# A change to a kernel

A Trainium2 kernel in raw Bass. Each change is traced through the code before it is run; then its result is given, and at the end why.

## The inputs

From the reference program:

~~~python
kernel_name = 'mk_seq_preln_d1_jaxref_r4_e4cb5b'
~~~

The reference program's inputs, by name, type and shape:

~~~text
L0_attn_x: float32 [8, 1024, 256]
L0_attn_ln1_g: float32 [256]
L0_attn_ln1_b: float32 [256]
L0_attn_ln2_g: float32 [256]
L0_attn_ln2_b: float32 [256]
L0_attn_Wr: float32 [256, 256]
L0_attn_Ww: float32 [256, 256]
L0_attn_Wk: float32 [256, 256]
L0_attn_Wv: float32 [256, 256]
L0_attn_Wo: float32 [256, 256]
L0_attn_time_decay: float32 [256]
L0_attn_time_first: float32 [256]
L0_attn_Wkey: float32 [1024, 256]
L0_attn_Wval: float32 [256, 1024]
L0_attn_Wrec: float32 [256, 256]
L0_ffn_expert_sel: float32 [32, 256]
L0_ffn_keys: float32 [32, 256, 128]
L0_ffn_values: float32 [32, 128, 256]
~~~

## The kernel

This version passes the check below. Parts that the changes do not touch are left out, as marked.

~~~python
from contextlib import ExitStack
import numpy as np
import concourse.bass as bass
from concourse import mybir
F32 = mybir.dt.float32
F32R = mybir.dt.float32r
BF16 = mybir.dt.bfloat16
U32 = mybir.dt.uint32
I32 = mybir.dt.int32
ALU = mybir.AluOpType
ACT = mybir.ActivationFunctionType
AX_X = mybir.AxisListType.X
P = 128
LN_EPS = 1e-5
WKV_EPS = 1e-8
B, S, D, F = 8, 1024, 256, 1024
E, DE, TOPK = 32, 128, 4
# ... lines 18 to 21 left out
KD = D // P
KF = F // P
assert S == 2 * TILE and D == 256
ROW = D + TOPK
BLOCK = 256
SUB = BLOCK // P
# ... lines 28 to 33 left out
RING = 8
UNIT = P
EARLY = ((N - TILE) * TOPK - E * (UNIT - 1)) // UNIT // (SUB * RING) * RING
UNITS = -(-((N * TOPK - E) // UNIT + E) // (SUB * RING)) * SUB * RING
NSTEPS = UNITS // SUB
NBLOCKS = UNITS
OUT_ROWS = N * TOPK
W = KD * DE + D
# ... lines 42 to 46 left out
HEAD = SUB * RING
assert FILL_SP == FILLS * FILL_RINGS and HEAD <= EARLY * SUB
LIST_ENDS, PLANNED = 1, 2
LATE_Y = RING // 2 * SUB * D
EXPERT_WORDS = RING * SUB * D + RING // 2 * SUB * (2 * KD * DE + ROW + 2 * KD * P + 2 * P) + SUB * TOPK + RING * SUB
# ... lines 52 to 58 left out
def after(eng, sem, count):
    if isinstance(count, int) and count <= 0:
        return
    eng.wait_ge(sem, count)
def program(nc, x, w_time, w_out, w_rec, w_key, w_val, ln_params, decay_in, sel_in, expert_in,
            consts_in, out, lists, expert_rows, residual):
    with ExitStack() as whole:
# ... lines 66 to 78 left out
        HALF = E * W * 4
# ... lines 80 to 82 left out
        values_hi = nc.alloc_sbuf_tensor_at("values_hi", [P, E, D], F32R, offset=arena_at + HALF - E * D * 4)
        experts_lo = nc.alloc_sbuf_tensor_at("experts_lo", [P, E, W], F32R, offset=arena_at + HALF)
# ... lines 85 to 89 left out
        plan_expert = keep("plan_expert", [P, UNITS], I32)
# ... lines 91 to 103 left out
        sent = [sem(f"sent_{r}") for r in range(RING)]
        y_done = sem("y_done")
        with ExitStack() as experts:
            running = expert_phase(nc, experts, sem, locals())
# ... lines 108 to 134 left out
def load_resid(eng, resid, residual, loaded, n):
    groups = slice(n * RESID_PIECE, (n + 1) * RESID_PIECE)
    eng.dma_start(resid[:, groups, :], residual[n * RESID_PIECE * P:(n + 1) * RESID_PIECE * P, :]
                  .rearrange("(g p) d -> p g d", p=P)).then_inc(loaded, 16)
def mix_phase(nc, mix, sem, g):
# ... lines 140 to 144 left out
    values_hi, experts_lo, experts_raw = g["values_hi"], g["experts_lo"], g["experts_raw"]
    plan_ready, resid, resid_loaded = g["plan_ready"], g["resid"], g["resid_loaded"]
    plan_read = g["plan_read"]
    plan_expert, plan_row, plan_mark, fill_row = (g[n] for n in ("plan_expert", "plan_row", "plan_mark",
# ... lines 149 to 257 left out
    ps = mix.enter_context(nc.psum_tensor("ps", [P, 8, 512], F32))
    TR, PR, VAL, MISC = 0, 2, 4, 6
# ... lines 260 to 286 left out
    def settled_on(eng, s, count):
        if isinstance(count, int):
            eng.wait_ge(s, count)
        else:
            with eng.register() as value:
                eng.reg_mov(value, count)
                eng.wait_ge(setup_v, 1)
                eng.wait_ge(s, value)
    def landed(eng, sems, p, pair, back, each=1):
        after(eng, sems[(p - back) % 2], 16 * each * (pair + (p - back) // 2 + 1))
# ... lines 297 to 310 left out
    def part(n):
        return slice(n * PART, (n + 1) * PART)
    def on_sync(sp):
# ... lines 314 to 323 left out
        def step(t, p, pair):
            has_t, has_u, has_v, has_next, _ = stages(t)
            if has_next:
                after(sp, xx_ready, t)
                sp.dma_start(x_sb[:, 1 - p], x[bass.ds((t + 1) * TILE, TILE), :]
                             .rearrange("(j p) d -> p j d", p=P)).then_inc(x_loaded[1 - p], 16)
            if has_v:
                after(sp, x1_ready, t - 1)
                sp.dma_start(residual[bass.ds((t - 2) * TILE, TILE), :]
# ... lines 333 to 346 left out
    def on_tensor(pe):
        def transposes(dst, src, k, ready):
            for j in range(J):
                mm = pe.transpose(ps[:, dst + k, j * P:(j + 1) * P], src[:, j, k * P:(k + 1) * P], ident)
            mm.then_inc(ready, 1)
        def passes(bank, w_parts, x_parts, n_k, ready):
# ... lines 353 to 355 left out
            for k in range(n_k):
                for w, m in ((w_hi, x_hi), (w_hi, x_lo), (w_lo, x_hi)):
                    mm = pe.matmul(bank, w(k), m(k), start=n == 0, stop=n == last)
                    n += 1
            mm.then_inc(ready, 1)
        def t1(tile, q):
            after(pe, xn1_ready, tile + 1)
            after(pe, xn2t_ready, 2 * tile - 2)
            after(pe, eg_exp, tile - 2)
            for k in range(KD):
                transposes(TR, xn1[:, q], k, t1_ready)
        def step(t, p, pair):
# ... lines 368 to 370 left out
            def second_transposes():
                if has_u:
                    for j in range(J):
                        pe.wait_ge(xn2_ready, J * U + j + 1)
                        for k in range(KD):
                            mm = pe.transpose(ps[:, TR + k, j * P:(j + 1) * P], xn2[:, j, k * P:(k + 1) * P], ident)
                            if j == J - 1:
                                mm.then_inc(t2_ready, 1)
            def branch_transposes():
                if has_v:
# ... lines 381 to 383 left out
                    for j in range(J):
                        for m in range(KD):
                            at = (j % 2) * D + m * P
                            mm = pe.transpose(ps[:, MISC + j // 2, at:at + P], th_c[:, m, j * P:(j + 1) * P], ident)
                    mm.then_inc(cmt_ready, 1)
            if isinstance(t, int) and t == 0:
                pe.wait_ge(loaded["ln"], 16)
                pe.wait_ge(loaded["t"], 16)
                for m in range(8):
# ... lines 393 to 395 left out
                    for k in range(KD):
                        mm = pe.matmul(ps[:, MISC, m:m + 1], raw_t[:, m // 2, k, (m % 2) * P:(m % 2 + 1) * P],
                                       ln[:, 1, k:k + 1], start=k == 0, stop=k == KD - 1)
                mm.then_inc(bias_done, 1)
                pe.wait_ge(split_lo, 1)
            if has_t:
                for m in range(8):
                    if m == 0:
                        after(pe, xn1t_ready, 2 * t + 2)
                        after(pe, kr_ready, KF * (t - 1) - 1)
                        after(pe, rank_used, t - 2)
                    elif m == 1:
                        after(pe, kr_ready, KF * (t - 1))
# ... lines 409 to 416 left out
                    c = slice((m % 2) * P, (m % 2 + 1) * P)
# ... lines 418 to 423 left out
            if isinstance(t, int) and t == 0:
# ... lines 425 to 430 left out
                for m in range(KD):
                    for k in range(KD):
                        mm = pe.matmul(ps[:, MISC + 1, D + KF + m:D + KF + m + 1],
                                       raw_r[:, k, m * P:(m + 1) * P], ln[:, 3, k:k + 1],
                                       start=k == 0, stop=k == KD - 1)
                mm.then_inc(bias_done, 1)
            def key(m):
# ... lines 438 to 441 left out
                if m < 2:
                    if has_t:
                        pe.wait_ge(ku_ready, 2 * t + m + 1)
                    elif m == 0:
                        after(pe, kr_ready, KF * U - 1)
                        pe.wait_ge(rank_used, V)
                    else:
                        after(pe, kr_ready, KF * U)
# ... lines 450 to 457 left out
            if has_v:
                after(pe, x3_ready, V + 1)
# ... lines 460 to 465 left out
            if has_u:
# ... lines 467 to 469 left out
                after(pe, x1_ready, U)
                for m in range(KD):
                    c = slice(m * P, (m + 1) * P)
                    passes(ps[:, MISC + m, :], (lambda k: wr_hi[:, k, c], lambda k: wr_lo[:, k, c]),
                           (lambda k: xn2t_hi[:, k, :], lambda k: xn2t_lo[:, k, :]), KD, rec_ready)
            if has_v:
# ... lines 476 to 480 left out
                for j in range(J):
                    for k in range(KD):
                        mm = pe.matmul(ps[:, TR, j * E:(j + 1) * E], x3t[:, k, j * P:(j + 1) * P],
                                       sel[:, k, :], start=k == 0, stop=k == KD - 1)
                mm.then_inc(logits_ready, 1)
            if has_next:
                t1(t + 1, 1 - p)
            def ranks():
# ... lines 489 to 493 left out
                for j in range(J + 1):
                    cols = ps[:, PR, j * E:(j + 1) * E]
                    for i in range(j):
                        mm = pe.matmul(cols, ones_bf[:], mask[:, i, :], start=i == 0,
                                       stop=j == J and i == j - 1)
                    if j < J:
                        mm = pe.matmul(cols, tri_bf[:], mask[:, j, :], start=j == 0, stop=True)
                mm.then_inc(rank_ready, 1)
            def outputs():
# ... lines 503 to 507 left out
                for j in range(J):
                    bank = ps[:, MISC + j // 2, (j % 2) * D:(j % 2 + 1) * D]
                    c = slice(j * P, (j + 1) * P)
                    for k in range(KD):
                        pe.matmul(bank, y_hi[:, k, c], wo_hi[:, k, :], start=k == 0, stop=False)
                        pe.matmul(bank, y_hi[:, k, c], wo_lo[:, k, :], start=False, stop=False)
                        mm = pe.matmul(bank, y_lo[:, k, c], wo_hi[:, k, :], start=False, stop=k == KD - 1)
                mm.then_inc(o_ready, 1)
            if has_u:
# ... lines 517 to 522 left out
                for f in range(KF):
# ... lines 524 to 528 left out
                    for m in range(KD):
                        bank = ps[:, VAL + m, :]
                        c = slice(m * P, (m + 1) * P)
# ... lines 532 to 536 left out
                    for m in range(KD):
                        mm = pe.matmul(ps[:, VAL + m, :], wv_hi[:, f, m * P:(m + 1) * P], k_lo[:, f, :],
                                       start=False, stop=f == KF - 1, skip_group_check=True)
                mm.then_inc(val_ready, 1)
# ... lines 541 to 545 left out
    def plan_sums(pe):
        pe.wait_ge(plan_counts, 1)
        for n, lhs in enumerate((ones_bf[0:PARTS, :], spread[:, 0, :])):
# ... lines 549 to 552 left out
    def on_scalar(act):
        def hi1(tile):
            for k in range(KD):
                act.wait_ge(t1_ready, 2 * tile + k + 1)
                act.activation(xn1t_hi[:, k, :], ps[:, TR + k, :], ACT.Copy).then_inc(hi1_ready, 1)
# ... lines 558 to 563 left out
        def step(t, p, pair):
# ... lines 565 to 567 left out
            if isinstance(t, int) and t == 0:
# ... lines 569 to 580 left out
                act.activation(wo_hi[:], raw_o[:], ACT.Copy).then_inc(split_hi, 1)
# ... lines 582 to 591 left out
            if has_u:
# ... lines 593 to 596 left out
                for k in range(KD):
                    act.wait_ge(t2_ready, 2 * U + k + 1)
                    act.activation(xn2t_hi[:, k, :], ps[:, TR + k, :], ACT.Copy).then_inc(hi2_ready, 1)
# ... lines 600 to 611 left out
            def square(m):
                if has_u:
                    act.wait_ge(kr_ready, KF * U + m + 1)
                    after(act, klo_ready, KF * U + m + 1 - KRING)
                    act.activation(ksq[:, m % KRING, :], kr[:, m % KRING, :], ACT.Square).then_inc(ksq_ready, 1)
                    act.activation(k_hi[:, m, :], kr[:, m % KRING, :], ACT.Square).then_inc(khi_ready, 1)
            def exponentials():
                if has_v:
                    act.wait_ge(logits_ready, V + 1)
                    after(act, mask_ready, V)
# ... lines 622 to 644 left out
            if has_v:
                for k in range(KD):
                    act.wait_ge(t3_ready, 2 * V + k + 1)
                    act.activation(x3t[:, k, :], ps[:, VAL + k, :], ACT.Copy).then_inc(x3t_ready, 1)
# ... lines 649 to 651 left out
            if has_next:
                after(act, xp_ready, t)
# ... lines 654 to 669 left out
            if has_t:
                for m in range(KD):
                    act.wait_ge(yprod_ready, 2 * t + m + 1)
                    act.activation(y_hi[:, m, :], th_r[:, m, :], ACT.Copy).then_inc(yhi_ready, 1)
            square(6)
            square(7)
            if isinstance(t, int) and t == 0:
                for n, (hi, raw) in enumerate(((wk_hi, raw_k), (wr_hi, raw_r), (wv_hi, raw_v))):
                    act.wait_ge(folded, n + 1)
                    act.activation(hi[:], raw[:], ACT.Copy).then_inc(split_hi, 1)
        def round_experts(first, end):
            act.wait_ge(val_ready, NT)
            for n in range(first, end):
                act.wait_ge(experts_loaded[n], 16)
                act.activation(values_hi[:, part(n), :], experts_raw[:, part(n), KD * DE:],
                               ACT.Copy).then_inc(experts_rounded, 1)
# ... lines 686 to 689 left out
    def on_vector(dve):
        def settled(s, n):
            settled_on(dve, s, n)
        def ln_stats(n, src, tile):
            after(dve, rs_ready[n], tile)
# ... lines 695 to 711 left out
        def split_experts(first, end):
            for n in range(first, end):
                dve.wait_ge(experts_rounded, n + 1)
                dve.tensor_tensor(experts_lo[:, part(n), KD * DE:], experts_raw[:, part(n), KD * DE:],
                                  values_hi[:, part(n), :].bitcast(F32),
# ... lines 717 to 723 left out
        def step(t, p, pair):
# ... lines 725 to 771 left out
            if has_u:
                dve.wait_ge(o_ready, U + 1)
                landed(dve, x1_stored, p, pair, 3)
                after(dve, x3_ready, U - 1)
# ... lines 776 to 877 left out
        def route(t, p, pair, V):
# ... lines 879 to 890 left out
            dve.tensor_copy(gates[:, bass.ds(V * J, J), :], top8[:, :, 0:TOPK])
# ... lines 892 to 899 left out
            after(dve, placed_ready, V)
# ... lines 901 to 978 left out
        def plan_head():
# ... lines 980 to 987 left out
            dve.tensor_copy(plan_expert[:, 0:HEAD], slot_f[:])
# ... lines 989 to 995 left out
        def plan_begin(dve):
# ... lines 997 to 1005 left out
            for c, row in enumerate((units_upto, offset, full_late)):
# ... lines 1007 to 1021 left out
        def plan_experts(dve):
            dve.wait_ge(plan_read, 1)
            dve.tensor_scalar(plan_mark[:, HEAD:UNITS], pe_[:], 1.0, float(SPACED), ALU.add, ALU.mult)
            dve.tensor_scalar(plan_expert[:, HEAD:UNITS], pe_[:], float(E - 1), None, ALU.min)
# ... lines 1026 to 1037 left out
    def on_gpsimd(pool):
        def ln_scale(n, tile):
            settled_on(pool, mv_ready[n], tile + 1)
# ... lines 1041 to 1050 left out
        def ln0_scale(tile, q):
            s = ln_step[0]
            settled_on(pool, mv_ready[0], tile + 1)
# ... lines 1054 to 1061 left out
            settled_on(pool, s, L0 * tile + 4)
# ... lines 1063 to 1065 left out
            pool.wait_ge(s, L0 * tile + 6)
            after(pool, xp_ready, tile - 1)
            pool.tensor_tensor(ratio[:, q, :], ln_a[:, 0, :], ln_d[:], ALU.mult)
            pool.tensor_tensor(rs[:, 0, :], ln_b[:], ln_d[:], ALU.mult).then_inc(s, 1)
            pool.wait_ge(s, L0 * tile + 7)
            pool.tensor_tensor(shift_n[:, 0, :], minus_mean[:, 0, :], rs[:, 0, :],
                               ALU.mult).then_inc(rs_ready[0], 1)
        def split(n, hi, lo, raw):
            pool.wait_ge(split_hi, n + 3)
            pool.tensor_tensor(lo[:], raw[:], hi[:].bitcast(F32), ALU.subtract).then_inc(split_rest, 1)
        def scatter(t, q, first, last):
            if not stages(t)[4]:
                return
            if first == 0:
                if isinstance(t, int) and t == NT + 2:
                    pool.wait_ge(area_cleared, 16 * (LIST_ROWS - OVERFLOW) // UNIT)
                settled_on(pool, slot_ready, t - 2)
            for n in range(first, last):
                pool.indirect_dma_start(
                    lists, bass.IndirectOffsetOnAxis(ap=slot[:, q, n:n + 1], axis=0),
                    rows[q][:, n // TOPK, :], None).then_inc(
                        last_scattered if isinstance(t, int) and t == NT + 2 else scattered[q], 16)
        def step(t, p, pair):
            has_t, has_u, has_v, has_next, _ = stages(t)
            U, V = t - 1, t - 2
            if isinstance(t, int) and t == 0:
                ln0_scale(t, 0)
            opening, closing, ending = (isinstance(t, int) and t == n for n in (NT - 1, NT, NT + 1))
            def places(tile):
                pool.wait_ge(place_ready, tile + 1)
                pool.tensor_tensor(chosen[:].rearrange("p (j k) e -> p j k e", j=J),
                                   chosen[:].rearrange("p (j k) e -> p j k e", j=J),
                                   place[:].unsqueeze(2).broadcast_to([P, J, TOPK, E]),
                                   ALU.mult).then_inc(placed_ready, 1)
            if has_u:
                ln_scale(1, U)
                if isinstance(t, int) and U == 0:
                    split(1, wr_hi, wr_lo, raw_r)
                    split(2, wv_hi, wv_lo, raw_v)
            if closing:
                places(V - 1)
            ahead = 5 if ending else 2
            scatter(t, 1 - p, 0, ahead)
            if has_u:
                pool.wait_ge(xn2_ready, J * (U + 1))
                pool.tensor_tensor(xp[:, 1 - p], xp[:, 1 - p], x_sb[:, 1 - p], ALU.add).then_inc(xx_ready, 1)
            if has_v:
                if not isinstance(V, int) or V > 0:
                    settled_on(pool, x3_ready, V)
                ln_scale(2, V)
            scatter(t, 1 - p, ahead, 6)
            if has_next:
                ln0_scale(t + 1, 1 - p)
            scatter(t, 1 - p, 6, 8)
            if has_t:
                for m in range(KD):
                    pool.wait_ge(thn_ready, 2 * t + m + 1)
                    pool.wait_ge(rden_ready, 2 * t + m + 1)
                    pool.tensor_tensor(th_r[:, m, :], th_r[:, m, :], u[:, m, :],
                                       ALU.mult).then_inc(yprod_ready, 1)
            scatter(t, 1 - p, 8, 16)
            if isinstance(t, int) and t == 0:
                split(0, wk_hi, wk_lo, raw_k)
            if has_v and not opening and not (isinstance(V, int) and V == NT - 1):
                places(V)
        run(pool, step)
    return on_sync, on_tensor, on_scalar, on_vector, on_gpsimd, plan_sums, plan
def expert_phase(nc, scope, sem, g):
    ident, plan_ready = g["ident"], g["plan_ready"]
    plan_expert, plan_row, plan_mark = g["plan_expert"], g["plan_row"], g["plan_mark"]
    lists, expert_rows = g["lists"], g["expert_rows"]
    scattered, last_scattered, filled, area_cleared, experts_split = (
        g[n] for n in ("scattered", "last_scattered", "filled", "area_cleared", "experts_split"))
    fill_row, zeros = g["fill_row"], g["zeros"]
    resid, residual, resid_loaded = g["resid"], g["residual"], g["resid_loaded"]
    def sb(name, shape, dt=F32):
        return scope.enter_context(nc.sbuf_tensor(name, shape, dt))
    def sems(name, n):
        return [sem(f"{name}_{i}") for i in range(n)]
    values_hi, experts_lo, experts_raw = g["values_hi"], g["experts_lo"], g["experts_raw"]
    plan_read, (plan_sums, plan) = g["plan_read"], g["mixing"][5:]
    SLOTS = RING // 2
    K_LAG, H_LAG, Y_LAG = 1, 2, 4
    HBANKS, YBANKS = 2, 2
    assert nc.sbuf_base == g["experts_at"]
    y = sb("y", [P, RING, SUB, D])
    keys = sb("keys", [P, SLOTS, SUB, 2, KD * DE], F32R)
    xr = sb("xr", [P, SLOTS, SUB, ROW])
    xt_hi, xt_lo = (sb(f"xt_{h}", [P, SLOTS, KD, BLOCK], F32R) for h in ("hi", "lo"))
    h_hi, h_lo = (sb(f"h_{h}", [P, SLOTS, BLOCK], F32R) for h in ("hi", "lo"))
    mark = sb("mark", [P, SUB, TOPK])
    dest = sb("dest", [P, RING, SUB], U32)
    assert nc.sbuf_base <= g["experts_end"]
    ps = scope.enter_context(nc.psum_tensor("ps2", [P, 8, 512], F32))
    XT, H, Y = 0, SLOTS, SLOTS + HBANKS
    rows_loaded = sems("rows_loaded", SLOTS)
    sent, y_done = g["sent"], g["y_done"]
    (xt_done, keyhi_ready, keylo_ready, h_done, xhi_ready, x_ready, hhi_ready, h_ready, ycopy_ready, mark_ready,
     dest_ready) = (sem(n) for n in ("xt_done keyhi_ready keylo_ready h_done xhi_ready x_ready hhi_ready "
                                     "h_ready ycopy_ready mark_ready dest_ready").split())
    def loop(eng, step, drain=0):
        with eng.Fori(1, NSTEPS // RING) as ring:
            for r in range(RING):
                step(RING * ring + r, r, ring)
        for i in range(NSTEPS, NSTEPS + drain):
            step(i, i % RING, i // RING)
    def raw_keys(e):
        return experts_raw[:, bass.ds(e, 1), 0:KD * DE].rearrange("p a w -> p (a w)")
    def of_units(eng, table, step, top):
        _, values = nc.values_load_multi_w_load_instructions(
            table[0:1, bass.ds(step * SUB, SUB)], engines=(eng.engine,), min_val=0, max_val=top,
            skip_runtime_bounds_check_because="make_plan writes all of the table, bounded, ahead of plan_ready")
        return values
    def enters(i):
        return not isinstance(i, int) or i < NSTEPS
    def lagging(i, lag):
        return not isinstance(i, int) or lag <= i < NSTEPS + lag
    def settled_on(eng, s, n, also=None):
        if isinstance(n, int):
            eng.wait_ge(s, n)
            if also:
                eng.wait_ge(also, n)
        else:
            with eng.register() as value:
                eng.reg_mov(value, n)
                eng.wait_ge(plan_ready, 1)
                eng.wait_ge(s, value)
                if also:
                    eng.wait_ge(also, value)
    def fill(eng, first):
        _, at = nc.values_load_multi_w_load_instructions(
            fill_row[0:1, first:first + FILLS], engines=(eng.engine,), min_val=0, max_val=OVERFLOW - UNIT)
        for row in at:
            eng.dma_start(lists[bass.ds(row, UNIT), :], zeros[:]).then_inc(filled, 16)
    def on_sync(sp):
        def step(i, r, ring):
            at = of_units(sp, plan_row, i, LIST_ROWS - UNIT)
            after(sp, x_ready, i - SLOTS + 1)
            for s, row in enumerate(at):
                sp.dma_start(xr[:, r % SLOTS, s, :], lists[bass.ds(row, UNIT), :]
                             ).then_inc(rows_loaded[r % SLOTS], 16)
        sp.wait_ge(plan_ready, LIST_ENDS)
        sp.wait_ge(scattered[0], 16 * NT // 2 * J * TOPK)
        sp.wait_ge(scattered[1], 16 * (NT // 2 - 1) * J * TOPK)
        for i in range(FILL_RINGS * RING):
            if i == RING:
                sp.wait_ge(plan_ready, PLANNED)
            step(i, i % RING, i // RING)
            if i % RING == RING - 1:
                fill(sp, i // RING * FILLS)
        with sp.Fori(FILL_RINGS, EARLY // RING) as ring:
            for r in range(RING):
                step(RING * ring + r, r, ring)
        sp.wait_ge(last_scattered, 16 * J * TOPK)
        sp.wait_ge(filled, 16 * E)
        sp.wait_ge(area_cleared, 16 * (LIST_ROWS - OVERFLOW) // UNIT)
# ... lines 1222 to 1228 stand in the diff
        def step(i, r, ring):
            if enters(i):
                pe.wait_ge(rows_loaded[r % SLOTS], 16 * SUB * (2 * ring + r // SLOTS + 1))
                for k in range(KD):
                    for s in range(SUB):
# ... lines 1234 to 1253 stand in the diff
                pe.wait_ge(x_ready, b + 1)
                after(pe, h_ready, b - HBANKS + 1)
                for s in range(SUB):
                    c = slice(s * P, (s + 1) * P)
                    n = 0
                    for k in range(KD):
                        for half, m in ((0, xt_hi), (0, xt_lo), (1, xt_hi)):
                            mm = pe.matmul(ps[:, H + q % HBANKS, c],
                                           keys[:, q, s, half, k * DE:(k + 1) * DE],
# ... lines 1263 to 1268 stand in the diff
                plan_sums(pe)
            if i == Y_LAG:
                pe.wait_ge(plan_read, 1)
                pe.wait_ge(experts_split, LOADS)
            step(i, i, 0)
        pe.wait_ge(plan_ready, PLANNED)
        loop(pe, step, drain=Y_LAG)
    def on_scalar(act):
        ends = []
        def step(i, r, ring):
            fills = isinstance(i, int) and i < FILL_RINGS * RING
            if fills and r == 0:
                e = FILL_SP + i // RING * FILLS
                _, ends[:] = nc.values_load_multi_w_load_instructions(
                    fill_row[0:1, e:e + FILLS], engines=(act.engine,), min_val=0, max_val=OVERFLOW - UNIT)
            if enters(i):
                q = r % SLOTS
                act.wait_ge(xt_done, i + 1)
# ... lines 1287 to 1302 stand in the diff
                    ins = act.activation(keys[:, q, s, 0, :], raw_keys(e), ACT.Copy)
                ins.then_inc(keyhi_ready, 1)
            if fills and r % (RING // FILLS) == 1:
                act.dma_start(lists[bass.ds(ends[r // (RING // FILLS)], UNIT), :], zeros[:]).then_inc(filled, 16)
        act.wait_ge(plan_ready, LIST_ENDS)
        for i in range(FILL_RINGS * RING):
            if i == RING:
                act.wait_ge(plan_ready, PLANNED)
            step(i, i % RING, i // RING)
        with act.Fori(FILL_RINGS, NSTEPS // RING) as ring:
            for r in range(RING):
                step(RING * ring + r, r, ring)
        for i in range(NSTEPS, NSTEPS + Y_LAG):
            step(i, i % RING, i // RING)
    def on_vector(dve):
        expert = {}
        def step(i, r, ring):
            if lagging(i, K_LAG):
                b, q = i - K_LAG, (r - K_LAG) % SLOTS
                if r == 0:
                    expert[b % RING if isinstance(b, int) else RING - 1] = of_units(dve, plan_expert, b, E - 1)
                dve.wait_ge(keyhi_ready, b + 1)
                for s, e in enumerate(expert[(r - K_LAG) % RING]):
                    ins = dve.tensor_tensor(keys[:, q, s, 1, :], raw_keys(e), keys[:, q, s, 0, :].bitcast(F32),
                                            ALU.subtract)
                ins.then_inc(keylo_ready, 1)
# ... lines 1329 to 1335 stand in the diff
                dve.wait_ge(xhi_ready, i + 1)
                dve.tensor_tensor(xt_lo[:, q].rearrange("p k b -> p (k b)"), ps[:, XT + q, :],
                                  xt_hi[:, q].rearrange("p k b -> p (k b)").bitcast(F32),
                                  ALU.subtract).then_inc(x_ready, 1)
                if r < RING - 1:
                    expert[r] = of_units(dve, plan_expert, i, E - 1)
            if lagging(i, H_LAG):
                b, q = i - H_LAG, (r - H_LAG) % SLOTS
                dve.wait_ge(hhi_ready, b + 1)
                dve.scalar_tensor_tensor(h_lo[:, q, :], ps[:, H + q % HBANKS, 0:BLOCK], 0.0,
                                         h_hi[:, q, :].bitcast(F32), ALU.max, ALU.subtract
                                         ).then_inc(h_ready, 1)
            if enters(i):
# ... lines 1349 to 1355 stand in the diff
        for i in range(RING):
            step(i, i, 0)
            if i in between:
                between[i](dve)
        dve.wait_ge(plan_ready, PLANNED)
# ... lines 1361 to 1368 stand in the diff
        for i in range(RING):
            step(i, i, 0)
        loop(pool, step)
        pool.wait_ge(last_scattered, 16 * J * TOPK)
        for r in range(RING):
            pool.wait_ge(sent[r], 16 * SUB * NSTEPS // RING)
    return on_sync, on_tensor, on_scalar, on_vector, on_gpsimd
def combine_phase(nc, scope, sem, g):
    gates, expert_rows, resid, out = g["gates"], g["expert_rows"], g["resid"], g["out"]
    resid_loaded = g["resid_loaded"]
    GROUPS = 2
    STEPS = N // P // GROUPS
    DEPTH = 8
    ye = scope.enter_context(nc.sbuf_tensor("ye", [P, DEPTH, GROUPS, TOPK, D], F32))
    ye_loaded = [sem(f"ye_loaded_{r}") for r in range(DEPTH)]
    stored = sem("stored")
    sum_step, diag_ready, pair_ready = (sem(n) for n in ("sum_step", "diag_ready", "pair_ready"))
    ident = g["ident"]
    ALONE, PAIR = 2, TOPK - 2
    ADDS = (ALONE + 1) * GROUPS
    DIAGS, BANKS = 4, 8
    diag = nc.alloc_sbuf_tensor_at("gate_diag", [P, DIAGS, GROUPS, PAIR, P], F32, offset=g["arena_at"] + g["HALF"])
    ps = scope.enter_context(nc.psum_tensor("ps3", [P, BANKS, 512], F32))
    assert DEPTH * GROUPS == RESID_PIECE
    sent, y_done = g["sent"], g["y_done"]
    def loop(eng, step):
        for i in range(DEPTH):
            step(i, i, 0)
        with eng.Fori(1, STEPS // DEPTH) as ring:
            for r in range(DEPTH):
                step(DEPTH * ring + r, r, ring)
    def on_sync(sp):
        def step(i, r, ring):
            tokens = GROUPS * P
            after(sp, sum_step, ADDS * (i - DEPTH + 1))
            sp.dma_start(ye[:, r], expert_rows[bass.ds(i * (tokens * TOPK), tokens * TOPK), :]
                         .rearrange("(g p k) d -> p g k d", p=P, k=TOPK)).then_inc(ye_loaded[r], 16)
        for r in range(RING):
            sp.wait_ge(sent[r], 16 * SUB * NSTEPS // RING)
        loop(sp, step)
    def on_vector(dve):
        def step(i, r, ring):
            if r == 0:
                first = isinstance(ring, int) and ring == 0
                dve.wait_ge(resid_loaded[not first], 16 * (RESID_AHEAD if first else RESID_PIECES - RESID_AHEAD))
            dve.wait_ge(ye_loaded[r], 16 * (ring + 1))
            for k in range(ALONE + 1):
                if k == ALONE:
                    dve.wait_ge(pair_ready, i + 1)
                for j in range(GROUPS):
                    if k > 0:
                        dve.wait_ge(sum_step, ADDS * i + (k - 1) * GROUPS + j + 1)
                    acc = resid[:, bass.ds(i * GROUPS + j, 1), :].rearrange("p a d -> p (a d)")
                    if k < ALONE:
                        dve.scalar_tensor_tensor(
                            acc, ye[:, r, j, k, :],
                            gates[:, bass.ds(i * GROUPS + j, 1), k:k + 1].rearrange("p a b -> p (a b)"),
                            acc, ALU.mult, ALU.add).then_inc(sum_step, 1)
                    else:
                        dve.tensor_tensor(acc, ps[:, r % BANKS, j * D:(j + 1) * D], acc,
                                          ALU.add).then_inc(sum_step, 1)
        loop(dve, step)
    def on_tensor(pe):
        def step(i, r, ring):
            pe.wait_ge(diag_ready, i + 1)
            pe.wait_ge(ye_loaded[r], 16 * (ring + 1))
            after(pe, sum_step, ADDS * (i - BANKS + 1))
            for j in range(GROUPS):
                for n in range(PAIR):
                    mm = pe.matmul(ps[:, r % BANKS, j * D:(j + 1) * D], diag[:, r % DIAGS, j, n, :],
                                   ye[:, r, j, ALONE + n, :], start=n == 0, stop=n == PAIR - 1)
            mm.then_inc(pair_ready, 1)
        loop(pe, step)
    def on_scalar(act):
        def diagonals(i, r):
            after(act, pair_ready, i - DIAGS + 1)
            for j in range(GROUPS):
                for n in range(PAIR):
                    ins = act.activation(
                        diag[:, r % DIAGS, j, n, :], ident, ACT.Copy,
                        scale=gates[:, bass.ds(i * GROUPS + j, 1), ALONE + n:ALONE + n + 1]
                        .rearrange("p a b -> p (a b)"))
            ins.then_inc(diag_ready, 1)
        def step(i, r, ring):
            diagonals(i, r)
            if isinstance(i, int) and i == 0:
                return
            store(i - 1, (r - 1) % DEPTH, ring if r else ring - 1)
        def store(i, r, ring):
# ... lines 1458 to 1464 stand in the diff
    return on_sync, on_tensor, on_scalar, on_vector
def kernel(**inputs):
    import concourse.bacc as bacc
    from concourse.bass_utils import run_bass_kernel_spmd
    a = {n.removeprefix("L0_attn_").removeprefix("L0_ffn_"): np.asarray(v) for n, v in inputs.items()}
    def rows_first(w, k):
        return w.T.reshape(k, P, -1).transpose(1, 0, 2)
    consts = np.zeros((P, C_END), np.float32)
    p = np.arange(P)
    consts[:, C_IDENT:C_IDENT + P] = np.eye(P)
    consts[:, C_TRI:C_TRI + P] = p[:, None] < p[None, :]
    consts[:, C_EXPERT:C_EXPERT + E] = np.arange(E)
    consts[:, C_LIST:C_LIST + E] = np.arange(E) * LIST
    consts[:, C_OUTROW:C_OUTROW + J * TOPK] = ((np.arange(J)[None, :, None] * P + p[:, None, None]) * TOPK
                                              + np.arange(TOPK) + SPACED).reshape(P, -1)
    consts[:, C_BLOCK:C_END] = np.arange(NBLOCKS)
    laid = {
        "x": a["x"].reshape(N, D),
        "w_time": np.stack([rows_first(a[n], KD) for n in ("Ww", "Wr", "Wk", "Wv")], axis=1),
        "w_out": rows_first(a["Wo"], KD),
        "w_rec": rows_first(a["Wrec"], KD),
        "w_key": rows_first(a["Wkey"], KD),
        "w_val": rows_first(a["Wval"], KF),
        "ln_params": np.stack([a[n].reshape(KD, P).T for n in ("ln1_g", "ln1_b", "ln2_g", "ln2_b")], axis=1),
        "decay_in": a["time_decay"].reshape(KD, P).T,
        "sel_in": rows_first(a["expert_sel"], KD),
        "expert_in": np.concatenate([a["keys"].reshape(E, KD, P, DE).transpose(2, 0, 1, 3).reshape(P, E, KD * DE),
                                     a["values"].transpose(1, 0, 2)], axis=2),
        "consts_in": consts,
    }
    nc = bacc.Bacc("TRN2", target_bir_lowering=False, num_devices=1)
    arrays, args = {}, {}
    for name, v in laid.items():
        arrays[f"in_{name}"] = np.ascontiguousarray(v)
        args[name] = nc.dram_tensor(f"in_{name}", v.shape, mybir.dt.from_np(v.dtype), kind="ExternalInput").ap()
    args["out"] = nc.dram_tensor("out_dram", (N, D), F32, kind="ExternalOutput").ap()
    args["lists"] = nc.dram_tensor("lists", (LIST_ROWS, ROW), F32, kind="Internal").ap()
    args["expert_rows"] = nc.dram_tensor("expert_rows", (N * TOPK, D), F32, kind="Internal").ap()
    args["residual"] = nc.dram_tensor("residual", (N, D), F32, kind="Internal").ap()
    program(nc, **args)
    r = run_bass_kernel_spmd(nc, [arrays], core_ids=[0])
    return r.results[0]["out_dram"].reshape(B, S, D)
~~~

## The check

Each version is built for the chip and then run in the instruction-level simulator with its race detector on. The run must end, and the outputs must be finite and agree with the reference within bounds. A version can fail by a data race, a semaphore race, a deadlock, NaN or inf, wrong values, a read of memory that it has not written, or a refusal by the build. The simulator fills memory that was never written with NaN and refuses most reads of bytes that still belong to an earlier tile. The race detector takes semaphore waits and drains, with what follows from them, as order. Queue order serves between TensorE's matmuls and transposes, except in the row-tile case below; on another engine it does not order a compute instruction's write after an earlier compute instruction's read, whatever the distance. It also counts as data races, when nothing orders them, two engines on one PSUM bank and 32-partition quadrant, reads included; two matmuls from different row tiles of one tiling mode into one bank and quadrant; and two Pool instructions in which different Q7 cores both read or both write the same 16 partitions, the cores being counted from each operand's start partition. A wait on an engine's compute instruction covers its earlier compute instructions. Most reads of SBUF or PSUM bytes last written under another tensor's name are refused, padding included.

## Change 1, to the kernel above

~~~diff
--- before.py
+++ after.py
@@ -1222,7 +1222,7 @@
         with sp.Fori(EARLY // RING, NSTEPS // RING) as ring:
             for r in range(RING):
                 step(RING * ring + r, r, ring)
-        sp.wait_ge(y_done, NSTEPS)
+        sp.wait_ge(y_done, SUB * NSTEPS)
         for n in range(RESID_AHEAD, RESID_PIECES):
             load_resid(sp, resid, residual, resid_loaded[1], n)
     def on_tensor(pe):
@@ -1234,20 +1234,6 @@
                         mm = pe.transpose(ps[:, XT + r % SLOTS, k * BLOCK + s * P:k * BLOCK + (s + 1) * P],
                                           xr[:, r % SLOTS, s, k * P:(k + 1) * P], ident)
                 mm.then_inc(xt_done, 1)
-            if lagging(i, Y_LAG):
-                b, q = i - Y_LAG, (r - Y_LAG) % SLOTS
-                experts = of_units(pe, plan_expert, b, E - 1)
-                pe.wait_ge(h_ready, b + 1)
-                after(pe, ycopy_ready, b - YBANKS + 1)
-                for s, e in enumerate(experts):
-                    v_hi = values_hi[:, bass.ds(e, 1), :].rearrange("p a w -> p (a w)")
-                    v_lo = experts_lo[:, bass.ds(e, 1), KD * DE:].rearrange("p a w -> p (a w)")
-                    cols = ps[:, Y + q % YBANKS, s * D:(s + 1) * D]
-                    c = slice(s * P, (s + 1) * P)
-                    pe.matmul(cols, h_hi[:, q, c], v_hi, start=True, stop=False)
-                    pe.matmul(cols, h_hi[:, q, c], v_lo, start=False, stop=False)
-                    mm = pe.matmul(cols, h_lo[:, q, c], v_hi, start=False, stop=True)
-                mm.then_inc(y_done, 1)
             if lagging(i, H_LAG):
                 b, q = i - H_LAG, (r - H_LAG) % SLOTS
                 pe.wait_ge(keylo_ready, b + 1)
@@ -1263,6 +1249,19 @@
                                            m[:, q, k, c], start=n == 0, stop=n == 3 * KD - 1)
                             n += 1
                 mm.then_inc(h_done, 1)
+            if lagging(i, Y_LAG):
+                b, q = i - Y_LAG, (r - Y_LAG) % SLOTS
+                experts = of_units(pe, plan_expert, b, E - 1)
+                pe.wait_ge(h_ready, b + 1)
+                after(pe, ycopy_ready, SUB * (b - YBANKS + 1))
+                for s, e in enumerate(experts):
+                    v_hi = values_hi[:, bass.ds(e, 1), :].rearrange("p a w -> p (a w)")
+                    v_lo = experts_lo[:, bass.ds(e, 1), KD * DE:].rearrange("p a w -> p (a w)")
+                    cols = ps[:, Y + q % YBANKS, s * D:(s + 1) * D]
+                    c = slice(s * P, (s + 1) * P)
+                    pe.matmul(cols, h_hi[:, q, c], v_hi, start=True, stop=False)
+                    pe.matmul(cols, h_hi[:, q, c], v_lo, start=False, stop=False)
+                    pe.matmul(cols, h_lo[:, q, c], v_hi, start=False, stop=True).then_inc(y_done, 1)
         pe.wait_ge(plan_ready, LIST_ENDS)
         for i in range(RING):
             if i == 2:
@@ -1287,16 +1286,17 @@
                 act.activation(xt_hi[:, q].rearrange("p k b -> p (k b)"), ps[:, XT + q, :],
                                ACT.Copy).then_inc(xhi_ready, 1)
                 experts = of_units(act, plan_expert, i, E - 1)
-            if lagging(i, Y_LAG):
-                b, q = i - Y_LAG, (r - Y_LAG) % RING
-                act.wait_ge(y_done, b + 1)
-                after(act, sent[q], 16 * SUB * (ring if r >= Y_LAG else ring - 1))
-                act.activation(y[:, q].rearrange("p s d -> p (s d)"), ps[:, Y + q % YBANKS, :],
-                               ACT.Copy).then_inc(ycopy_ready, 1)
             if lagging(i, H_LAG):
                 b, q = i - H_LAG, (r - H_LAG) % SLOTS
                 act.wait_ge(h_done, b + 1)
                 act.activation(h_hi[:, q, :], ps[:, H + q % HBANKS, 0:BLOCK], ACT.Relu).then_inc(hhi_ready, 1)
+            if lagging(i, Y_LAG):
+                b, q = i - Y_LAG, (r - Y_LAG) % RING
+                after(act, sent[q], 16 * SUB * (ring if r >= Y_LAG else ring - 1))
+                for s in range(SUB):
+                    act.wait_ge(y_done, SUB * b + s + 1)
+                    act.activation(y[:, q, s, :], ps[:, Y + q % YBANKS, s * D:(s + 1) * D],
+                                   ACT.Copy).then_inc(ycopy_ready, 1)
             if enters(i):
                 q = r % SLOTS
                 for s, e in enumerate(experts):
@@ -1329,7 +1329,7 @@
             if enters(i):
                 q = r % SLOTS
                 dve.wait_ge(rows_loaded[r % SLOTS], 16 * SUB * (2 * ring + r // SLOTS + 1))
-                after(dve, dest_ready, i)
+                after(dve, dest_ready, SUB * i)
                 dve.tensor_tensor(mark[:], xr[:, q, :, D:ROW],
                                   plan_mark[:, bass.ds(i * SUB, SUB)].unsqueeze(2).broadcast_to([P, SUB, TOPK]),
                                   ALU.subtract).then_inc(mark_ready, 1)
@@ -1349,7 +1349,7 @@
                 after(dve, sent[r], 16 * SUB * ring)
                 dve.wait_ge(mark_ready, i + 1)
                 dve.tensor_reduce(dest[:, r, :], mark[:], AX_X, ALU.min,
-                                  apply_absolute_value=True).then_inc(dest_ready, 1)
+                                  apply_absolute_value=True).then_inc(dest_ready, SUB)
         split_last, plan_begin, plan_counted, plan_experts, plan_rows = plan
         between = {0: plan_counted, 1: split_last, 2: plan_experts, 3: plan_rows}
         plan_begin(dve)
@@ -1361,8 +1361,8 @@
         loop(dve, step, drain=H_LAG)
     def on_gpsimd(pool):
         def step(i, r, ring):
-            settled_on(pool, ycopy_ready, i + 1, dest_ready)
             for s in range(SUB):
+                settled_on(pool, ycopy_ready, SUB * i + s + 1, dest_ready if s == 0 else None)
                 pool.indirect_dma_start(
                     expert_rows, bass.IndirectOffsetOnAxis(ap=dest[:, r, s:s + 1], axis=0), y[:, r, s, :],
                     None, bounds_check=OUT_ROWS - 1, oob_is_err=False).then_inc(sent[r], 16)
@@ -1458,7 +1458,7 @@
             act.wait_ge(sum_step, ADDS * (i + 1))
             act.dma_start(out[bass.ds(i * (GROUPS * P), GROUPS * P), :].rearrange("(g p) d -> p g d", p=P),
                           resid[:, bass.ds(i * GROUPS, GROUPS), :]).then_inc(stored, 16)
-        act.wait_ge(y_done, NSTEPS)
+        act.wait_ge(y_done, SUB * NSTEPS)
         loop(act, step)
         store(STEPS - 1, DEPTH - 1, STEPS // DEPTH - 1)
         act.wait_ge(stored, 16 * STEPS)
~~~

### Trace

1. Hunks in order.
 - Sync tail: the final wait on `y_done` goes from `NSTEPS` to `SUB * NSTEPS`.
 - TensorE: the `Y_LAG` block (banks `ps[:, Y + q % YBANKS]`) moves behind the `H_LAG` block. Its `ycopy_ready` count is scaled by `SUB`, and `y_done` is incremented once per `s`.
 - ScalarE: the Y copy moves behind the Relu and splits into two copies, one per `s`, each with its own `y_done` wait and `ycopy_ready` increment.
 - VectorE: the wait before `mark` becomes `SUB * i`, and the reduce increments `dest_ready` by `SUB`.
 - GpSimd: `settled_on` moves inside the `s` loop, with `SUB * i + s + 1`, and `dest_ready` only for `s == 0`.
 - Combine: the ScalarE wait on `y_done` is scaled.

2. Constants. `BLOCK = 256` and `P = 128`, so `SUB = 2`. `D = 256`, `SLOTS = 4`, `HBANKS = YBANKS = 2`, so `XT = 0`, `H = 4`, `Y = 6`. `ps2` is `[P, 8, 512]` F32, so each index of the second axis is 512 × 4 = 2048 bytes, one whole bank. Y uses banks 6 and 7, with `s = 0` in columns 0:256 and `s = 1` in columns 256:512 of the same bank.

3. Are the `y_done` counts consistent? Block b adds 2, so after block b the value is 2b+2. ScalarE waits for `SUB * b + s + 1`: for b=0, 1 then 2; for b=5, 11 then 12. The last block, NSTEPS-1, ends at 2·NSTEPS, which is what the sync tail and the combine wait ask for. The printed waits on `y_done` are all scaled.

4. Are the `ycopy_ready` counts consistent? ScalarE adds 2 per block. TensorE before block b waits for 2(b-1): nothing for b=0 and b=1 (0 is skipped by `after`), 2 for b=2, meaning both copies of block 0, the previous user of bank 6. That protects a bank between blocks. GpSimd for i=0 waits for 1, then 2; for i=9, 19 then 20. Each DMA of `y[:, r, s, :]` follows the copy that wrote that half.

5. Does `dest_ready` still gate properly? After reduce i it holds 2i+2. GpSimd at `s == 0` asks for 2i+1, which 2i cannot meet and 2i+2 does. The VectorE wait of 2i before `mark` of step i is met by reduce i-1. At `s == 1` the argument is `None`; the same queue has already passed the wait for `s == 0`. An increment of 2 from a compute instruction stands against the Trainium skill's quick-reference line (SKILL page "Trainium Kernel Development and Optimization") that compute semaphores increment by 1. Whether the builder enforces that is not printed, so it stays a small doubt, not a finding.

6. Does swapping the blocks break reuse of `h_hi`? On ScalarE at step i the Relu writes slot (i-2) % 4, last read by the Y matmuls of block i-6. Before this Relu, ScalarE passed at step i-1 the waits for block i-5, ending at 2(i-5)+2. TensorE finishes matmuls in program order, so block i-6 is done. Example i=8: the Relu writes slot 2, old block 2; step 7 waited for block 3, value 8. `h_lo` is written by VectorE after `hhi_ready`, which follows that same Relu, so it inherits the order.

7. Can the new order deadlock? Step 4 on TensorE: H of block 2 needs `keylo_ready` 3, `x_ready` 3 and `h_ready` 1, all from earlier steps of the other engines. Then Y of block 0 needs `h_ready` 1. ScalarE at step 4: Relu for block 2 needs `h_done` 3, which TensorE issues before Y, then the copies need `y_done` 1 and 2, which TensorE issues next. At step 6, Y of block 2 needs `ycopy_ready` 2, given by ScalarE at step 4. At the drain, i = NSTEPS+3, only Y runs. No cycle shows in these lines.

8. Now the split copy itself: does ScalarE's first copy share a bank with a TensorE write in flight? For block 0, TensorE issues three matmuls into bank 6 columns 0:256, the third carrying `.then_inc(y_done, 1)`, and then at once, with no wait between, three matmuls into bank 6 columns 256:512. ScalarE runs `act.wait_ge(y_done, SUB * b + s + 1)`, that is 1, and then `act.activation(y[:, q, s, :], ps[:, Y + q % YBANKS, s * D:(s + 1) * D], ACT.Copy)` reading bank 6 columns 0:256, all 128 partitions. Both accesses cover all four quadrants of bank 6.

9. Does some other wait order the two? For the read to follow the `s = 1` writes, ScalarE would need a count of 2 or another signal issued after them. Before the copy in this step it waits for `xt_done` and `h_done`, which TensorE issues ahead of the Y block, and for `sent[q]`, which comes from an older use of the `y` slot. For the writes to follow the read, TensorE would need `ycopy_ready` 1 between the two values of `s`; its only wait, `after(pe, ycopy_ready, SUB * (b - YBANKS + 1))`, stands before the loop and concerns block b-2. Neither direction is ordered.

10. Do disjoint columns save it? The Trainium skill's PSUM page says that a collision is by bank and 32-partition quadrant, even at different addresses, and that hardware neither arbitrates nor stalls but raises an error and returns wrong data. The check counts it as a data race likewise. Formerly one `y_done` per block, on the last matmul, meant both halves were written before ScalarE touched the bank; that protection went with the split. The same overlap occurs at a middle block, b=9 in bank 7 (`y_done` 19 opens the read while the matmuls leading to 20 run), and at the last block.

11. Remaining places. The second copy, at value 2b+2, follows all six matmuls and is safe. `start=True` at `s = 1` clears the bits of the whole bank, but the `s = 0` group has ended, so no sum is lost. The destination `y[:, q, s, :]` is `[P, 256]`, matching its source, and the operands are legal for ScalarE.

12. Weighing: the semaphore arithmetic, slot reuse and progress hold in the printed lines. The unordered ScalarE read of the first half against TensorE's writes of the second half in one bank is present in every block on every schedule as missing order, so the race detector should report it at the first Y block. The forecast is a data race, a PSUM bank conflict between `s = 0` copy and `s = 1` matmuls; the increment of 2 is a much smaller risk at build.

Verdict before the run: it fails with a data race (chance of passing: 4 in 100).

### Result

The version failed with a data race.

~~~text
PsumBankConflict: PSUM bank conflict (core 0): Activation READ(ps2) and the earlier PE WRITE(ps2) both use PSUM bank 6, partitions 0-31, and nothing orders them: the earlier instruction is PE instruction #3846 and engine Activation is only synchronized with PE instructions through #3843.
Prior Instruction I-4038 :  PE Matmult out=[dt.float32@ps2_set+3328:[[4096, 128], [1, 256]]] in=[dt.float32r@values_hi_49_set:R[PE_tmp_4026][[8192, 128], [1, 256]], dt.float32r@h_lo_set+128:[[1024, 128], [1, 128]]] start_tensor_calc=False stop_tensor_calc=True tile_size=(128, 128) tile_position=(0, 0)  update:S[y_done]++1
Current Instruction I-6323 : ACT Activation wait:S[y_done]>=1 out=[dt.float32@y_set:[[4096, 128], [1, 256]]] in=[dt.float32@ps2_set+3072:[[4096, 128], [1, 256]], 0, 1, 0] func=ActivationFunctionType.Copy  update:S[ycopy_ready]++1
~~~

## Trying a fix

Step 8 found it: the ACT read at `S[y_done]>=1` starts at ps2 offset 3072, bank 6's first half. PE #3846 writes offset 3328, its second half, while Activation is synchronized only through #3843. Each half needs its own bank and `ycopy_ready` wait.

~~~diff
--- before.py
+++ after.py
@@ -1254,9 +1254,9 @@
                 experts = of_units(pe, plan_expert, b, E - 1)
                 pe.wait_ge(h_ready, b + 1)
-                after(pe, ycopy_ready, SUB * (b - YBANKS + 1))
                 for s, e in enumerate(experts):
+                    after(pe, ycopy_ready, SUB * b + s - YBANKS + 1)
                     v_hi = values_hi[:, bass.ds(e, 1), :].rearrange("p a w -> p (a w)")
                     v_lo = experts_lo[:, bass.ds(e, 1), KD * DE:].rearrange("p a w -> p (a w)")
-                    cols = ps[:, Y + q % YBANKS, s * D:(s + 1) * D]
+                    cols = ps[:, Y + s, 0:D]
                     c = slice(s * P, (s + 1) * P)
                     pe.matmul(cols, h_hi[:, q, c], v_hi, start=True, stop=False)
@@ -1296,5 +1296,5 @@
                 for s in range(SUB):
                     act.wait_ge(y_done, SUB * b + s + 1)
-                    act.activation(y[:, q, s, :], ps[:, Y + q % YBANKS, s * D:(s + 1) * D],
+                    act.activation(y[:, q, s, :], ps[:, Y + s, 0:D],
                                    ACT.Copy).then_inc(ycopy_ready, 1)
             if enters(i):
~~~

The first copy reads bank 6 while the second group writes bank 7. Reuse waits become 1 and 2 for block 1, so each half's previous copy is finished; block 0 waits for nothing. ScalarE supplies those copies one step earlier, so no cycle arises. Bank 7 is now first used at step 4, where `plan_read` and `h_ready` already stand before it. The remaining risk is the `dest_ready` increment of `SUB` or an omitted line. Chance of passing: 90 in 100.

The patched version passed the check.

The run confirms a cure in the simulator; the patched version was not run on a chip. It keeps the split copies and sends. It gives up slack: TensorE's matmuls of each half now wait for the same half's copy of block b-1, where block b-2 was enough. Which banks `plan_sums` writes and what raises `plan_read` stand in left-out lines, so the first use of bank 7 at step 4 rests on the run there. "Each half needs its own bank" is too strong: holding both copies until `y_done` reaches `SUB * b + SUB` would also order them, losing the overlap. The printed lines show no other such place.

## Why change 1 failed

The rule comes from the check's text and the Trainium skill's PSUM page: two engines on one bank and 32-partition quadrant, with nothing that orders them, conflict even in disjoint columns. In the passing kernel, one `y_done` on the last of the six matmuls protected the read.

A chip would be harmed wherever the accesses overlap in time: the page gives `PSUM_COLLISION`, status 1004 and mostly wrong reads.

The trace in hindsight. The forecast was right. Steps 8 to 10 decided it, and they hold. The fault showed in bank 6 at block 0, as step 12 expected. Recounted values hold, among them 19 and 20 for b=9 in bank 7, and 8 for block 3 in step 6.

Step 5's doubt about incrementing `dest_ready` by `SUB` is settled for the build and simulator: the patched version passed with that line untouched. It settles nothing about the chip.

To carry over. When one completion signal for a PSUM bank is split so that a reader may start on half of it, check whether the writer's next instructions still target that same bank and quadrant with nothing that orders them against the read; disjoint columns give no protection.
